# A change to a kernel

A Trainium2 kernel in raw Bass for eight cores. Each change is traced through the code before it is run; then its result is given, and at the end why.

## The inputs

From the reference program:

~~~python
kernel_name = 'mk_decoder_preln_d2_seqx_r8_c76c82'
~~~

The reference program's inputs, by name, type and shape, before any split over the cores:

~~~text
x: float32 [4, 256, 256]
ctx_512: float32 [4, 1601, 64]
L0_attn_W_qkvz: float32 [256, 12288]
L0_attn_W_ba: float32 [256, 64]
L0_attn_conv_w: float32 [8192, 4]
L0_attn_dt_bias: float32 [32]
L0_attn_A_log: float32 [32]
L0_attn_norm_weight: float32 [128]
L0_attn_W_out: float32 [4096, 256]
L0_xattn_Wq: float32 [2048, 256]
L0_xattn_w_kc_q: float32 [16, 128, 192]
L0_xattn_w_kc_kv: float32 [16, 128, 64]
L0_xattn_W_qr: float32 [16, 192, 64]
L0_xattn_W_kr: float32 [16, 64, 64]
L0_xattn_Wo: float32 [256, 2048]
L0_ffn_w_gate: float32 [1024, 256]
L0_ffn_w_up: float32 [1024, 256]
L0_ffn_w_down: float32 [256, 1024]
L1_attn_Wq: float32 [256, 256]
L1_attn_Wk: float32 [64, 256]
L1_attn_Wv: float32 [64, 256]
L1_attn_Wp: float32 [256, 256]
L1_xattn_Wq: float32 [256, 256]
L1_xattn_Wkv_expand: float32 [512, 64]
L1_xattn_Wout: float32 [256, 256]
L1_ffn_gate_weight: float32 [64, 256]
L1_ffn_w_gate: float32 [64, 256, 96]
L1_ffn_w_up: float32 [64, 256, 96]
L1_ffn_w_down: float32 [64, 96, 256]
~~~

## The kernel

This version passes the check below. Parts that the changes do not touch are left out, as marked.

~~~python
import math
from contextlib import ExitStack
import concourse.bass as bass
import concourse.mybir as mybir
F32, BF16 = mybir.dt.float32, mybir.dt.bfloat16
ALU = mybir.AluOpType
ACT = mybir.ActivationFunctionType
AX_X = mybir.AxisListType.X
P = 128
CORES = 8
B, SEQ, D = 4, 256, 256
KD = D // P
C = SEQ // P
# ... lines 14 to 17 left out
class Shared:
# ... lines 19 to 22 left out
        self.ident = self.sb("ident", [P, 4, P])
        self.neghalf = self.sb("neghalf", [P, 16])
        self.sems = []
        self.bank = ctx.enter_context(nc.psum_tensor("bank", [P, 8, BANK], F32))
    def sb(self, name, shape):
        return self.ctx.enter_context(self.nc.sbuf_tensor(name, shape, F32))
# ... lines 29 to 35 left out
def start(nc, m, x, ident4, fetch, fetch_small):
    s_load = m.sem("st_load")
    with nc.Block() as block:
# ... lines 39 to 43 left out
        def _(act):
            act.dma_start(m.ident[:], ident4.rearrange("p (n q) -> p n q", n=4)).then_inc(s_load, 16)
# ... lines 46 to 50 left out
def layer_norm(nc, m, tag, tiles, fetch=None):
# ... lines 52 to 54 left out
    with ExitStack() as tmp:
        def sb(name, shape):
            return tmp.enter_context(nc.sbuf_tensor(f"{tag}_{name}", shape, F32))
# ... lines 58 to 60 left out
        with nc.Block() as block:
# ... lines 62 to 92 left out
            def _(act):
                for j, t in enumerate(tiles):
                    act.wait_ge(s_tr, j + 1)
                    nc.scalar.activation(m.xnT[:, :, P * t:P * t + P],
                                         m.bank[:, t, 0:KD * P].rearrange("p (k n) -> p k n", k=KD),
                                         ACT.Copy).then_inc(s_copied, 1)
# ... lines 99 to 105 left out
AT_V = AT_O + C * D
# ... lines 107 to 121 left out
class LayerNorm:
# ... lines 123 to 138 left out
    def scale(self, dve, t):
# ... lines 140 to 149 left out
    def copy(self, act, t):
        act.wait_ge(self.n.s_tr, self.count[t])
        self.nc.scalar.activation(self.m.xnT[:, :, P * t:P * t + P],
                                  self.m.bank[:, self.banks[t], 0:KD * P].rearrange("p (k n) -> p k n", k=KD),
                                  ACT.Copy).then_inc(self.n.s_done, 1)
# ... lines 155 to 167 left out
HK, GR, HW = 16, 2, P
HV = HK * GR
TAPS = 4
J = 4
ROUNDS = HK // J
NT = J * C
# ... lines 174 to 184 left out
class DeltaGates:
    ROWS = ROUNDS * GR * C * J
    def __init__(self, nc, m, ctx, d, gates):
# ... lines 188 to 190 left out
        def sb(name, shape, dt=F32):
            return ctx.enter_context(nc.sbuf_tensor(f"dg_{name}", shape, dt))
# ... lines 193 to 198 left out
        self.parts = sb("parts", [self.ROWS, 3, P], BF16)
        self.rest = sb("rest", [self.ROWS, 2, P])
# ... lines 201 to 223 left out
    def tensor_rows(self, pe):
        pe.wait_ge(self.s["lay"], C + 1)
        self.nc.tensor.transpose(self.turned, self.lay[:].rearrange("p e c r j -> p (e c r j)"),
                                 self.m.ident[:, 0, :]).then_inc(self.s["turned"], 1)
    def vector(self, dve):
# ... lines 229 to 265 left out
        v.tensor_tensor(self.rest[:, 0], self.turned, self.parts[:, 0], ALU.subtract).then_inc(s["r1"], 1)
        dve.wait_ge(s["r1"], 1)
        v.tensor_copy(self.parts[:, 1], self.rest[:, 0]).then_inc(s["p1"], 1)
        dve.wait_ge(s["p1"], 1)
        v.tensor_tensor(self.parts[:, 2], self.rest[:, 0], self.parts[:, 1], ALU.subtract).then_inc(s["r2"], 1)
# ... lines 271 to 275 left out
    def scalar(self, act):
# ... lines 277 to 282 left out
        a.activation(self.ex[:], self.ab[:], ACT.Exp, scale=-1.0).then_inc(s["ex"], 1)
# ... lines 284 to 286 left out
        a.activation(self.al[:], self.g[:], ACT.Exp, scale=-1.0).then_inc(s["al"], 1)
        act.wait_ge(s["cum"], 1)
        a.activation(self.eg[:], self.cum, ACT.Exp, scale=-1.0).then_inc(s["eg"], 1)
        act.wait_ge(s["turned"], 1)
        a.activation(self.parts[:, 0], self.turned, ACT.Copy).then_inc(s["p0"], 1)
class Count:
    def __init__(self, sem, names):
        self.sem, self.n = sem, len(names)
# ... lines 295 to 298 left out
    def after(self, e, name):
        return e * self.n + self.index[name] + 1 + 2 * self.n
def delta_attention(nc, m, norm, d, pool, fold, norms):
    s_w, s_wz = m.sem("dn_w"), m.sem("dn_wz")
    s_wqk, s_cst, s_cw = m.sem("dn_w_qk"), m.sem("dn_cst"), [m.sem(f"dn_cw{s}") for s in range(2)]
    with ExitStack() as tmp:
        def sb(name, shape):
            return tmp.enter_context(nc.sbuf_tensor(f"dn_{name}", shape, F32))
# ... lines 307 to 324 left out
def delta_rounds(nc, m, d, gates, first_gates, w, wz, cw, constants, s_w, s_wqk, s_wz, s_cw, s_cst, pool, fold, norms):
    GS = [(h, c) for h in range(GR) for c in range(C)]
    SG = [(h, c) for c in range(C) for h in range(GR)]
    TOP = 6
    PR = GR * J // 2
# ... lines 330 to 344 stand in the diff
    TAIL += [("a", g) for g in range(2)]
    TAIL += [("xt", 1, h) for h in range(GR)] + [("a", g) for g in range(2, 4)] + [("out", 2), ("out", 3)]
    ZJ = [("z", q) for q in range(4)]
    SUMS = [("sr",), ("ss",)] + [("a", g) for g in range(4)]
    PROJ = PJ + ZJ + SUMS
    RING = FRONT + LEVEL_JOBS + TAIL
    RING += [("pad", TOP + n) for n in range(-len(RING) % 8)]
    assert len(RING) % 8 == 0
    FOLD_A = dict(enumerate([PJ[0], PJ[2]] + [FILL[l] for l in range(1, TOP)] + [("z", 1)]))
    FOLD_B = dict(enumerate([PJ[3]] + [("pad", l) for l in range(1, TOP)] + [("z", 2), ("sr",), ("z", 3)], 1))
    assert list(FOLD_A) == list(range(fold.PAIRS)) and list(FOLD_B) == list(range(1, fold.STEPS))
    FOLD_READ = {job: (fold.read_a, i + 1) for i, job in FOLD_A.items()}
    FOLD_READ.update((job, (fold.read_b, i)) for i, job in FOLD_B.items())
    EARLY = 2
    V_PROJ = [("conv", ch, i, j) for ch in CH for i in range(1, TAPS) for j in range(J)]
    A_PROJ = [("raw", ch, hf) for ch in CH for hf in range(2)]
    TAP = [("tap", ch) for ch in CH]
    SILU = [("silu", ch) for ch in CH]
# ... lines 363 to 369 stand in the diff
    V += [("t1", TOP, c) for c in range(C)] + ["yd"]
    V += [("u0", h) for h in range(GR)] + [("o0", h) for h in range(GR)] + [("ks", h) for h in range(GR)]
# ... lines 372 to 378 stand in the diff
    A += [(n, c, h) for c in range(C) for n in ("sq", "xt") for h in range(GR)]
    G_AHEAD = ["r", "nk", "rq", "r2", "c2"] + [("ec", g) for g in range(4)]
    G = ["xi"] + [("r", h) for h in range(GR)]
    G += [(n, 0, h) for h in range(GR) for n in ("rp", "xn")]
    G += [("xg", h) for h in range(GR)] + [(n, 1, h) for h in range(GR) for n in ("rp", "xn")]
    MAT = [j for j in RING if j not in PROJ and j[0] != "pad"]
    pj, vj, aj = (Count(m.sem(f"dn_proj_{n}"), s) for n, s in (("pe", PJ + ZJ), ("dve", V_PROJ), ("act", A_PROJ)))
    qj = Count(m.sem("dn_sums_pe"), SUMS)
    pm, vm, am, gm = (Count(m.sem(f"dn_mat_{n}"), s) for n, s in (("pe", MAT), ("dve", V), ("act", A), ("pool", G)))
    zj = Count(m.sem("dn_gate_act"), ZJ)
    gh = Count(m.sem("dn_ahead_act"), AHEAD)
    vh, ph = Count(m.sem("dn_ahead_dve"), V_AHEAD), Count(m.sem("dn_ahead_pool"), G_AHEAD)
    sj, tj = Count(m.sem("dn_silu_act"), SILU), Count(m.sem("dn_tap_act"), TAP)
    s_rows = m.sem("dn_rows_loaded")
    s_pad, s_wo = m.sem("dn_pad"), m.sem("dn_wo")
    nw, masks, swap = constants
    LAST_CONV = V_PROJ[-1]
    def reader(job):
# ... lines 397 to 402 stand in the diff
            return vm, ("x0", job[1])
        if n in ("t1", "x") and job[1] < TOP:
            return vm, job[:3]
        if job[:2] == ("y", TOP - 1):
            return (am if job[2] == 0 else vm), "yd"
        if n == "y":
            return am, job[:3]
        if job[:2] == ("x", TOP):
            return am, ("y", TOP, job[2])
        if n in ("s", "xt"):
            return am, job
# ... lines 414 to 416 left out
    FIRST = dict(zip(PJ + ZJ, [1, 2, 3, 4, 5, 6, 7, 0, 1, 2, 3, 4]))
    def bank_of(job):
        return RING.index(job) % 8
    def bank_in(e, job):
        return FIRST[job] if first(e) else bank_of(job)
    fold.bank_a = {i: bank_of(job) for i, job in FOLD_A.items()}
    fold.bank_b = {i: bank_of(job) for i, job in FOLD_B.items()}
    def rounds(eng, front, project, rest, gates_ahead):
        project(0, 0)
        gates_ahead(0, 0)
        for e in range(ROUNDS):
            front(e, e % 2)
            if not last_round(e):
                project(e + 1, 1 - e % 2)
            rest(e, e % 2)
    def first(e):
        return e == 0
    def last_round(e):
        return e == ROUNDS - 1
    with ExitStack() as tmp:
        def sb(name, shape):
            return tmp.enter_context(nc.sbuf_tensor(f"dn_{name}", shape, F32))
# ... lines 439 to 449 left out
        nk, rq, r2 = sb("nk", [P, NT]), sb("rq", [P, NT]), sb("r2", [P, NT])
# ... lines 451 to 465 left out
        vp = sb("vp", [P, GR, NT, HW])
        kd = sb("kd", [P, GR, J, HW])
# ... lines 468 to 489 left out
        with nc.Block() as block:
            @block.sync
            def _(sp):
                for e in range(ROUNDS):
# ... lines 494 to 499 left out
                    else:
                        sp.wait_ge(pj.sem, pj.after(e - 1, ZJ[-1]))
                        sp.dma_start(wz, d["dn_wz"][e]).then_inc(s_wz, 16)
                    sp.wait_ge(qj.sem, qj.after(e - 1, ("a", 3)))
                    for n in range(3):
                        sp.dma_start(rows[n:n + 1, :], first_gates.parts[4 * J * e:4 * J * e + 4 * J, n, :]).then_inc(s_rows, 16)
                    if not last_round(e):
                        sp.wait_ge(pj.sem, pj.after(e, PJ[-1]))
                        sp.dma_start(w, d["dn_w"][e + 1]).then_inc(s_w, 16)
                    else:
                        sp.wait_ge(pj.sem, pj.after(e, PJ[-1]))
# ... lines 511 to 513 left out
                        sp.wait_ge(qj.sem, qj.after(e, ("sr",)))
                        for i in range(2, fold.SLOTS):
                            fold.load(sp, i)
                    sp.wait_ge(pm.sem, pm.after(e - 1, ("out", 3)))
# ... lines 518 to 522 left out
            def _(pe):
                pe.sem_inc(pj.sem, pj.credit())
                pe.sem_inc(qj.sem, qj.credit())
                pe.sem_inc(pm.sem, pm.credit())
                first_gates.tensor_logits(pe)
                def take(job, e, now):
                    n = RING.index(job)
                    if first(e) and job in PROJ:
                        return FIRST.get(job, n % 8)
                    k, r = n - 8, now
                    if k < 0:
                        k, r = k + len(RING), now - 1
                    while (RING[k] not in FOLD_READ if last_round(r) and RING[k] in PROJ else
                           RING[k][0] == "pad" and not (last_round(r) and RING[k] in FOLD_READ)):
                        k -= 8
                        if k < 0:
                            k, r = k + len(RING), r - 1
                    if last_round(r) and RING[k] in FOLD_READ:
                        pe.wait_ge(*FOLD_READ[RING[k]])
                    elif RING[k] in PROJ:
                        if RING[k][0] == "p":
                            pe.wait_ge(aj.sem, aj.after(r + 1, ("raw",) + RING[k][1:]))
                        elif RING[k][0] == "z":
                            pe.wait_ge(zj.sem, zj.after(r + 1, RING[k]))
                        elif RING[k][0] == "sr":
                            pe.wait_ge(gh.sem, gh.after(r + 1, ("sr",)))
                        elif RING[k][0] == "a":
                            pe.wait_ge(vh.sem, vh.after(r + 1, ("e", RING[k][1])))
                        else:
                            pe.wait_ge(vh.sem, vh.after(r + 1, "ss"))
                    else:
# ... lines 554 to 573 stand in the diff
                    pe.wait_ge(zj.sem, zj.after(0, ZJ[-1]))
                    pe.wait_ge(s_pad, 3)
                    sum_rows(e)
                    sum_columns(e)
                    for g in range(4):
                        decay_rows(e, g)
                def decay_rows(e, g):
                    bank = take(("a", g), e, e - 1)
                    if first(e):
                        for had in [n for n in SUMS[:2 + g] if bank_of(n) == bank]:
                            if had == ("sr",):
                                pe.wait_ge(gh.sem, gh.after(0, had))
                            else:
                                pe.wait_ge(vh.sem, vh.after(0, "ss" if had == ("ss",) else ("e", had[1])))
                    pe.wait_ge(s_rows, 48 * (e + 1))
                    nc.tensor.matmul(m.bank[:, bank, :], ones3[:], rows[:, J * P * g:J * P * g + J * P],
                                     start=True, stop=True).then_inc(qj.sem, 1)
                def sum_rows(e):
                    bank = take(("sr",), e, e - 1)
# ... lines 593 to 596 left out
                    last.then_inc(qj.sem, 1)
                def sum_columns(e):
                    bank = take(("ss",), e, e - 1)
                    pe.wait_ge(gh.sem, gh.after(e, ("sr",)))
# ... lines 601 to 611 stand in the diff
                                first_gates.tensor_sums(pe)
                                first_gates.tensor_rows(pe)
                            for had in [p for p in PJ[:n] if FIRST[p] == bank]:
                                pe.wait_ge(aj.sem, aj.after(0, ("raw",) + had[1:]))
                            if bank == 7:
                                pe.wait_ge(first_gates.s["eg"], 1)
# ... lines 618 to 629 stand in the diff
                    for c in range(C):
                        bank = take(("kk", c), e, e)
                        for j in range(J):
                            last = nc.tensor.matmul(m.bank[:, bank, P * j:P * j + P], k[:, j, P * c:P * c + P],
                                                    k[:, j, P * c:P * c + P], start=True, stop=True)
                        last.then_inc(pm.sem, 1)
                    for c in range(C):
                        bank = take(("qk", c), e, e)
                        for j in range(J):
# ... lines 639 to 648 stand in the diff
                        for j in range(J):
# ... lines 650 to 665 stand in the diff
                        fold.first_products(pe, i, take(FOLD_A[i], e, e))
                    if i in FOLD_B:
                        fold.second_products(pe, i, take(FOLD_B[i], e, e))
                def rest(e, s):
# ... lines 670 to 682 stand in the diff
                        return first_bank
                    def turns(l, c):
                        bank = two_banks(("y", l, c))
                        for i in range(PR):
                            for r in range(2):
                                last = nc.tensor.transpose(m.bank[:, bank + r, N64 * i:N64 * i + N64],
                                                           X[half(r), c, i].rearrange("p t n -> p (t n)"),
                                                           m.ident[half(r), 0, half(r)])
                                if i == PR - 1:
                                    last.then_inc(pm.sem, 1)
                    def t1_products(l, c):
                        bank = two_banks(("t1", l, c))
                        for i in range(PR):
                            for r, t in BLOCKS:
# ... lines 697 to 699 left out
                                if i == PR - 1 and t == 1:
                                    last.then_inc(pm.sem, 1)
                    def x_products(l, c):
                        bank = two_banks(("x", l, c))
                        for i in range(PR):
                            for r, t in BLOCKS:
# ... lines 706 to 708 left out
                                if i == PR - 1 and r == 1:
                                    last.then_inc(pm.sem, 1)
                    def low_products(c):
                        bank = job(("t1", TOP, c))
# ... lines 713 to 717 left out
                        last.then_inc(pm.sem, 1)
                    def high_products(c):
                        bank = two_banks(("x", TOP, c))
                        for i in range(PR):
                            for t in range(2):
# ... lines 723 to 725 left out
                                if i == PR - 1:
                                    last.then_inc(pm.sem, 1)
                    def product(name, lhsT, rhs):
# ... lines 729 to 732 left out
                        last.then_inc(pm.sem, 1)
                    for c in range(C):
                        pe.wait_ge(vm.sem, vm.after(e, ("x0", c)))
                        turns(0, c)
                    for l in range(1, TOP):
                        for c in range(C):
# ... lines 739 to 749 stand in the diff
                            pe.wait_ge(vm.sem, vm.after(e, ("x", l, c)))
                            turns(l, c)
                    for c in range(C):
                        low_products(c)
                    for c in range(C):
                        pe.wait_ge(vm.sem, vm.after(e, ("t1", TOP, c)))
                        pe.wait_ge(am.sem, am.after(e, ("y", TOP - 1, c)))
                        high_products(c)
                    for h in range(GR):
                        pe.wait_ge(am.sem, am.after(e, ("y", TOP, 0)))
                        product(("u0", h), lambda j: full(0, h, j), lambda j: vp[:, h, C * j, :])
                    for h in range(GR):
                        pe.wait_ge(vm.sem, vm.after(e, ("u0", h)))
                        product(("s", h), lambda j: kd[:, h, j, :], lambda j: U[:, h, j, :])
                    for h in range(GR):
                        product(("o0", h), lambda j: AT[:, 2 * h, j, :], lambda j: U[:, h, j, :])
                    for h in range(GR):
                        pe.wait_ge(am.sem, am.after(e, ("s", h)))
# ... lines 768 to 770 left out
                    ahead(("z", 1))
                    if last_round(e):
                        folded(TOP + 1)
                    for h in range(GR):
                        pe.wait_ge(gm.sem, gm.after(e, ("r", h)))
                        pe.wait_ge(am.sem, am.after(e, ("y", TOP, 1)))
                        pe.wait_ge(vm.sem, vm.after(e, "yd"))
                        product(("u1", h), lambda j: full(1, h, j), lambda j: R[:, h, j, :])
                    ahead(("z", 2))
                    if last_round(e):
                        folded(TOP + 2)
# ... lines 782 to 784 left out
                    if not last_round(e):
                        sum_rows(e + 1)
                    pe.wait_ge(s_wo, e * 16 + 16)
                    for c in range(C):
                        for h in range(GR):
                            bank = job(("xt", c, h))
                            pe.wait_ge(gm.sem, gm.after(e, ("xn", c, h)))
                            for j in range(J):
                                last = nc.tensor.transpose(m.bank[:, bank, P * j:P * j + P], xn[:, 2 * h + c, j, :],
                                                           m.ident[:, 0, :])
                            last.then_inc(pm.sem, 1)
                        if c == 0 and not last_round(e):
                            ahead(("z", 3))
# ... lines 798 to 803 stand in the diff
                            for a in range(2):
                                for h in range(GR):
                                    j = 2 * n + a
# ... lines 807 to 816 stand in the diff
            @block.scalar
            def _(act):
                act.sem_inc(aj.sem, aj.credit())
                act.sem_inc(am.sem, am.credit())
# ... lines 821 to 826 left out
                def gate(e, s, n):
                    act.wait_ge(pj.sem, pj.after(e, ("z", n)))
# ... lines 829 to 832 left out
                def gates_ahead(e, s):
# ... lines 834 to 846 left out
                def sums(e):
                    act.wait_ge(qj.sem, qj.after(e, ("sr",)))
                    nc.scalar.activation(srow, m.bank[:, bank_of(("sr",)), :], ACT.Copy).then_inc(gh.sem, 1)
                def raw_copy(e, ch, hf):
                    act.wait_ge(vj.sem, vj.after(e - 1, ("conv", ch, TAPS - 1, J - 1)))
                    act.wait_ge(pj.sem, pj.after(e, ("p", ch, hf)))
                    nc.scalar.activation(raw[:, ch, 2 * hf:2 * hf + 2, TAPS - 1:],
                                         m.bank[:, bank_in(e, ("p", ch, hf)), :].rearrange("p (j t) -> p j t", j=2),
                                         ACT.Copy).then_inc(aj.sem, 1)
                def first_tap(e, s, ch):
                    if ch == 0:
                        act.wait_ge(s_cw[s], (e - s) * 8 + 16)
                        act.wait_ge(pm.sem, pm.after(e - 2, ("qs", GR - 1)))
                    act.wait_ge(aj.sem, aj.after(e, ("raw", ch, 1)))
                    for j in range(J):
# ... lines 862 to 867 stand in the diff
                            raw_copy(e, ch, hf)
                        first_tap(e, s, ch)
                        if ch >= EARLY:
                            silu(e, s, ch - EARLY)
                def rest(e, s):
                    def bank(name):
                        act.wait_ge(pm.sem, pm.after(e, name))
                        return four(bank_of(name))
                    def pair_of(name):
                        act.wait_ge(pm.sem, pm.after(e, name + (1,)))
                        return pair(bank_of(name + (0,)))
                    act.wait_ge(s_pad, 4)
                    def scaled_gates(tiles):
                        act.wait_ge(ph.sem, ph.after(e, "rq"))
                        act.wait_ge(zj.sem, zj.after(e, ZJ[-1]))
                        for n in tiles:
                            zz = z[s][:, n].rearrange("p h n -> p (h n)")
                            last = nc.scalar.activation(zz, zz, ACT.Copy, scale=rq[:, n:n + 1])
                        return last
                    more = not last_round(e)
                    if not more:
                        act.wait_ge(pj.sem, pj.after(e, ZJ[-1]))
                        for i in range(2):
                            fold.copy_first(act, i)
                    for l in range(TOP):
                        if not more and l:
                            fold.copy_first(act, l + 1)
                        elif more and l in FILL:
                            if FILL[l][0] == "p":
                                raw_copy(e + 1, *FILL[l][1:])
                            else:
                                gate(e + 1, 1 - s, FILL[l][1])
                        for c in range(C):
                            src = pair_of(("y", l, c))
                            if l < TOP - 1:
                                nc.scalar.activation(Y[:, c], src, ACT.Copy).then_inc(am.sem, 1)
                            else:
                                nc.scalar.activation(Y[:, c, 1], src[:, 1], ACT.Copy).then_inc(am.sem, 1)
# ... lines 906 to 909 left out
                        if l == 3:
                            scaled_gates(range(NT // 2, NT)).then_inc(am.sem, 1)
# ... lines 912 to 918 left out
                    last.then_inc(am.sem, 1)
                    for c in range(C):
                        src = pair_of(("x", TOP, c))
                        nc.scalar.activation(Yf[half(0), c, :, :, half(1)].rearrange("p m t n -> p t m n"), src[half(0)],
                                             ACT.Copy, scale=-1.0).then_inc(am.sem, 1)
                    if more:
                        silu(e + 1, 1 - s, 1)
                    for h in range(GR):
                        nc.scalar.activation(S[:, h], bank(("s", h)), ACT.Copy).then_inc(am.sem, 1)
                    def ahead(n):
                        if not last_round(e):
                            gate(e + 1, 1 - s, n)
                    def square(c, h):
                        nc.scalar.activation(sqx[:, 2 * h + c], xg[:, h, c::C, :], ACT.Square).then_inc(am.sem, 1)
# ... lines 933 to 937 left out
                    def turned(c):
                        for h in range(GR):
                            nc.scalar.activation(xT[:, 2 * h + c], bank(("xt", c, h)), ACT.Copy,
                                                 scale=nw[:, 0:1]).then_inc(am.sem, 1)
                    ahead(1)
                    ahead(2)
# ... lines 944 to 950 left out
                        square(1, h)
                    ahead(3)
                    if more:
                        silu(e + 1, 1 - s, 2)
# ... lines 955 to 961 stand in the diff
            @block.gpsimd
            def _(pool):
                t = nc.gpsimd
                t.memset(raw[:, :, :, 0:TAPS - 1], 0.0).then_inc(s_pad, 1)
# ... lines 966 to 972 left out
                pool.sem_inc(ph.sem, ph.credit())
                pool.wait_ge(s_cst, 48)
                def scaled_decays(e):
                    beta = gates[:, e, 0]
                    pool.wait_ge(vh.sem, vh.after(e, "ss"))
                    t.tensor_tensor(rr[:], ssv[:], m.neghalf[:].rearrange("p (a t) -> p a t", a=2), ALU.pow).then_inc(ph.sem, 1)
                    pool.wait_ge(ph.sem, ph.after(e, "r"))
                    pool.wait_ge(vm.sem, vm.after(e - 1, ("u1", GR - 1)))
                    t.tensor_tensor(nk[:], ssv[:, 1], rr[:, 1], ALU.mult).then_inc(ph.sem, 1)
                    t.tensor_scalar(rq[:], rr[:, 0], float(HW) ** -0.5, None, ALU.mult).then_inc(ph.sem, 1)
                    t.tensor_tensor(r2[:], rr[:, 1], rr[:, 1], ALU.mult).then_inc(ph.sem, 1)
                    pool.wait_ge(ph.sem, ph.after(e, "r2"))
                    t.tensor_tensor(c2[:], beta, r2[:].unsqueeze(2).to_broadcast([P, NT, GR]), ALU.mult).then_inc(ph.sem, 1)
                    pool.wait_ge(ph.sem, ph.after(e, "c2"))
                    for g, (h, c) in enumerate(SG):
                        pool.wait_ge(vh.sem, vh.after(e, ("e", g)))
                        at = 2 * h + c
                        t.tensor_tensor(Ec[:, at], E[:, at], cols(c2[:, c::C, h]), ALU.mult).then_inc(ph.sem, 1)
                def front(e, s):
                    pool.wait_ge(pm.sem, pm.after(e - 1, ("xt", 1, GR - 1)))
                    pool.wait_ge(pm.sem, pm.after(e - 1, ("out", 3)))
                    x = X.rearrange("p c m t n -> p (c m t) n")
                    t.tensor_copy(x, eye.unsqueeze(1).to_broadcast([P, 2 * C * PR, N64])).then_inc(gm.sem, 1)
                def rest(e, s):
                    for h in range(GR):
                        pool.wait_ge(vm.sem, vm.after(e, ("ks", h)))
                        t.tensor_tensor(R[:, h], vp[:, h, 1::C, :], ks[:, h], ALU.subtract).then_inc(gm.sem, 1)
# ... lines 1000 to 1006 left out
                    for h in range(GR):
                        pool.wait_ge(vm.sem, vm.after(e, ("o1", h)))
                        pool.wait_ge(am.sem, am.after(e, "zs"))
# ... lines 1010 to 1018 left out
            def _(dve):
# ... lines 1020 to 1037 left out
                def project(e, s):
                    dve.wait_ge(s_cw[s], (e - s) * 8 + 16)
                    if first(e):
                        half_taps(e, s, range(24))
                def source(e, name):
                    dve.wait_ge(pm.sem, pm.after(e, name))
                    return four(bank_of(name))
                def front(e, s):
# ... lines 1046 to 1049 left out
                    def triangle(c):
                        src = bank(("kk", c))
                        for h in range(GR):
                            dve.wait_ge(ph.sem, ph.after(e, ("ec", SG.index((h, c)))))
# ... lines 1054 to 1061 left out
                    for c in range(C):
                        triangle(c)
                    for c in range(C):
                        src = bank(("qk", c))
# ... lines 1066 to 1081 stand in the diff
                    dve.wait_ge(qj.sem, qj.after(e, ("ss",)))
                    sums = m.bank[:, n, :].rearrange("p (b i x) -> p i b x", b=4, i=4)[:, :, :, 0]
                    t.tensor_scalar(ssv[:].rearrange("p a t -> p (a t)").rearrange("p (i b) -> p i b", i=4), sums, 1e-6, None,
                                    ALU.add).then_inc(vh.sem, 1)
                def decays(e, numbers):
                    dve.wait_ge(ph.sem, ph.after(e - 1, ("ec", 3)))
                    for g in numbers:
                        h, c = SG[g]
                        dve.wait_ge(qj.sem, qj.after(e, ("a", g)))
                        src = m.bank[:, bank_of(("a", g)), :]
                        t.tensor_tensor_scan(E[:, 2 * h + c].rearrange("p j n -> p (j n)"), src,
                                             m.ident[:].rearrange("p j n -> p (j n)"), 0.0, ALU.mult,
                                             ALU.add).then_inc(vh.sem, 1)
                def gates_ahead(e, s):
                    norms(e)
                    decays(e, range(4))
                def rest(e, s):
# ... lines 1099 to 1101 left out
                    def ahead(*numbers, folded=()):
                        if not last_round(e):
                            half_taps(e + 1, 1 - s, numbers)
                        else:
                            for i in folded:
                                fold.copy_second(dve, i)
                    if last_round(e):
                        dve.wait_ge(pm.sem, pm.after(e - 1, ("qs", GR - 1)))
                        fold.copy_second(dve, 1)
                    def pair_of(name):
                        dve.wait_ge(pm.sem, pm.after(e, name + (1,)))
# ... lines 1113 to 1115 left out
                            t.tensor_tensor(T1[:, c], pair_of(("t1", l, c)),
                                            masks[:, l, :].unsqueeze(1).unsqueeze(1).to_broadcast([P, 2, PR, N64]),
                                            ALU.mult).then_inc(vm.sem, 1)
# ... lines 1119 to 1124 left out
                    for c in range(C):
                        dve.wait_ge(pm.sem, pm.after(e, ("t1", TOP, c)))
                        t.tensor_copy(T6[:, c], m.bank[:, bank_of(("t1", TOP, c)), 0:PR * N64].rearrange("p (m n) -> p m n", m=PR)
                                      ).then_inc(vm.sem, 1)
                    dve.wait_ge(am.sem, am.after(e, ("y", TOP - 1, 1)))
# ... lines 1130 to 1137 left out
                    for h in range(GR):
                        dve.wait_ge(am.sem, am.after(e, "zs"))
# ... lines 1140 to 1149 left out
                    for h in range(GR):
                        dve.wait_ge(am.sem, am.after(e, ("sq", 0, h)))
# ... lines 1152 to 1159 left out
                    for h in range(GR):
                        dve.wait_ge(am.sem, am.after(e, ("sq", 1, h)))
# ... lines 1162 to 1165 left out
                    for n in range(4):
# ... lines 1167 to 1169 left out
                        dve.wait_ge(pm.sem, pm.after(e, ("out", n)))
                        dve.wait_ge(vm.sem, vm.after(e, ("x+", n - 1)) if n % 2 else vm.after(e - 1, ("x+", n + 1)))
                        t.tensor_tensor(tile, m.bank[:, bank_of(("out", n)), 0:D], tile, ALU.add).then_inc(vm.sem, 1)
# ... lines 1173 to 1182 left out
class LatentFold:
# ... lines 1184 to 1238 left out
    def copy_first(self, act, i):
        nc, bank = self.nc, self.m.bank
# ... lines 1241 to 1247 left out
        nc.scalar.activation(self.wouts[:, i, :], bank[:, n, 4 * L:4 * L + D], ACT.Copy).then_inc(self.read_a, 1)
    def copy_second(self, dve, i):
        t, bank = self.nc.vector, self.m.bank
# ... lines 1251 to 1259 left out
def latent_attention(nc, m, d, pool, fold, room, nxt):
# ... lines 1261 to 1281 left out
    parts = {}
# ... lines 1283 to 1285 left out
        parts[name] = room.part(at, *dims)
# ... lines 1287 to 1300 left out
    def tensor(pe):
# ... lines 1302 to 1330 left out
        def transposes(v):
# ... lines 1332 to 1334 left out
            nc.tensor.transpose(m.bank[0:LAST, 4, 0:P], prob[:, v % 2, P * (LT - 1):LEN],
                                m.ident[:, 0, :]).then_inc(s_tr, 1)
# ... lines 1337 to 1397 left out
    def scalar(act):
        for n in range(PAIRS):
            if n == PAIRS // 2:
                act.wait_ge(s_kt, 1)
                nc.scalar.activation(rot[0:L, HALF:LEN], rot[L:2 * L, HALF:LEN], ACT.Copy).then_inc(s_kh, 1)
            act.wait_ge(s_q, n + 1)
            nc.scalar.activation(q2[:, 2 * n:2 * n + 2, :],
                                 m.bank[:, 4 + n % 2, :].rearrange("p (h n) -> p h n", h=2),
                                 ACT.Copy).then_inc(s_qc, 1)
        def copy(v, n):
            act.wait_ge(s_tr, 4 * v + n + 2)
            nc.scalar.activation(PT[:, v // PER % 2, 4 * n:4 * n + 4, P * (v % PER):P * (v % PER) + P],
                                 m.bank[:, 4 + (n + 1) % 3, :].rearrange("p (a t) -> p a t", a=4),
                                 ACT.Copy).then_inc(s_pa, 1)
        for u in range(UNITS + 1):
# ... lines 1413 to 1429 left out
            if u > PER and u % PER == 0:
                p = u // PER - 2
                act.wait_ge(s_pv, p + 1)
                nc.scalar.activation(cT[:, p, :], m.bank[:, 7, 0:SEQ], ACT.Copy).then_inc(s_ctc, 1)
        for t in range(C):
            act.wait_ge(s_pv, PAIRS + t)
            nc.scalar.activation(cT[:, PAIRS - 1, P * t:P * t + P], m.bank[:, END_BANKS[t], P * t:P * t + P],
                                 ACT.Copy).then_inc(s_ctc, 1)
# ... lines 1438 to 1586 left out
G, GH, HD = 4, 4, 16
WIDE_HD = 32
# ... lines 1589 to 1597 left out
class ContextKeys:
    def __init__(self, nc, ctx, weights):
# ... lines 1600 to 1602 left out
        self.V = ctx.enter_context(nc.sbuf_tensor("ctx_V", [P, C, self.VH, WIDE_HD], F32))
        self.zero, self.projected, self.copied = (nc.alloc_semaphore(name=f"ctx_{n}") for n in ("zero", "projected", "copied"))
    def project(self, nc, m, pe):
        W = self.weights.held
        pe.wait_ge(self.weights.loaded, 16 * len(self.weights.names))
        for g in range(G):
            last = nc.tensor.matmul(m.bank[:, g // 2, SEQ * (g % 2):SEQ * (g % 2) + SEQ], W["wk"][:, g, 0, 0, :],
                                    W["ctxT"][:, 0, :], start=True, stop=True)
        for c in range(C):
            last = nc.tensor.matmul(m.bank[:, 2, D * c:D * c + D], W["ctxT"][:, 0, P * c:P * c + P], W["wv"][:, 0, :],
                                    start=True, stop=True)
        last.then_inc(self.projected, 1)
    def copy_keys(self, nc, m, act):
        act.wait_ge(self.projected, 1)
        for half in range(2):
            nc.scalar.activation(self.kT[:, 2 * half:2 * half + 2, :],
                                 m.bank[:, half, :].rearrange("p (g t) -> p g t", g=2), ACT.Copy).then_inc(self.copied, 1)
    def copy_values(self, nc, m, act):
        act.wait_ge(self.zero, 1)
        nc.scalar.activation(self.V[:, :, :, 0:HD], m.bank[:, 2, :].rearrange("p (c h n) -> p c h n", c=C, n=HD),
                             ACT.Copy).then_inc(self.copied, 1)
def causal_attention(nc, m, tag, weights, mask, mask_loaded, context, keys_of, room, norm, nxt):
# ... lines 1625 to 1628 left out
    VH = wv.shape[2] // HD
# ... lines 1630 to 1636 left out
    V = keys_of.V if context else room.part(AT_V, C, VH, WIDE_HD)
# ... lines 1638 to 1651 left out
    def zeros():
        nc.gpsimd.memset(V[:, :, :, HD:WIDE_HD], 0.0).then_inc(s_zero, 1)
        nc.gpsimd.memset(keys_of.V[:, :, :, HD:WIDE_HD], 0.0).then_inc(keys_of.zero, 1)
# ... lines 1655 to 1740 left out
    def scalar(act):
        if context:
            act.wait_ge(s_q, 1)
            nc.scalar.activation(qT[:], queries(0), ACT.Copy).then_inc(s_qs, 1)
        else:
            act.wait_ge(s_zero, 1)
            act.wait_ge(s_v, 1)
            nc.scalar.activation(V[:, :, :, 0:HD], m.bank[:, 7, 0:C * VH * HD].rearrange("p (c h n) -> p c h n", c=C, h=VH),
                                 ACT.Copy).then_inc(s_vc, 1)
# ... lines 1750 to 1755 left out
        def turned(g):
# ... lines 1757 to 1759 left out
            nc.scalar.activation(PT[:, g % 2, 0], m.bank[:, 4, :].rearrange("p (r t) -> p r t", r=GH),
                                 ACT.Copy).then_inc(s_pa, 1)
        def context_of(g):
            act.wait_ge(s_pv, g + 1)
            nc.scalar.activation(OT[:, g, :], m.bank[:, BANK_OF[g], 0:P], ACT.Copy).then_inc(s_otc, 1)
# ... lines 1765 to 1828 left out
EXPERTS, TOP, EW = 64, 8, 96
# ... lines 1830 to 1861 left out
def experts(nc, m, w, room, norm, out, s_out):
# ... lines 1863 to 1867 left out
    parts = {}
# ... lines 1869 to 1871 left out
        parts[name] = room.part(at, *dims)
        at += math.prod(dims)
    assert at <= AT_PT
    weight, lg, rest, sel, ex, em, top, tot, rec, sg, wg, h, hT = parts.values()
# ... lines 1876 to 1922 left out
    def scalar(act):
        act.wait_ge(s_sub, 1)
        nc.scalar.activation(ex[:], ex[:], ACT.Exp).then_inc(s_exp, 1)
        for e in range(STEPS + 1):
# ... lines 1927 to 1932 left out
            if e:
# ... lines 1934 to 1937 left out
                nc.scalar.activation(hT[:, v % 2], m.bank[:, 4 + v % 2, 0:GW].rearrange("p (c t) -> p c t", c=HT),
                                     ACT.Copy).then_inc(s_htc, 1)
# ... lines 1940 to 1948 left out
    def vector(dve):
# ... lines 1950 to 1955 left out
        nc.vector.match_replace(rest[:], top[:], lg[:], NEG).then_inc(s_rep, 1)
        dve.wait_ge(s_rep, 1)
        nc.vector.tensor_tensor(sel[:], rest[:], lg[:], ALU.not_equal).then_inc(s_sel, 1)
# ... lines 1959 to 2145 left out
~~~

## The check

Each version is built for the chip and then run in the instruction-level simulator with its race detector on. The run must end, and the outputs must be finite and agree with the reference within bounds. A version can fail by a data race, a semaphore race, a deadlock, NaN or inf, wrong values, a read of memory that it has not written, or a refusal by the build. The simulator fills memory that was never written with NaN and refuses most reads of bytes that still belong to an earlier tile.

## Change 1, to the kernel above

~~~diff
--- before.py
+++ after.py
@@ -330,15 +330,16 @@
     BLOCKS = [(r, t) for r in range(2) for t in range(2)]
     CH = range(2 + GR)
     NCH = len(CH)
-    FRONT = [("kk", c) for c in range(C)] + [("qk", c) for c in range(C)] + [("k",)]
+    FRONT = [("kk", c) for c in range(C)] + [("qk", c) for c in range(C)]
+    V_ACT = 2
     def two(*name):
         return [name + (c, bank) for c in range(C) for bank in range(2)]
     PJ = [("p", ch, hf) for ch in CH for hf in range(2)]
-    FRONT += [("v", g) for g in range(4)] + [("n", c) for c in range(C)] + PJ[:2] + [("pad", 0)] + PJ[2:4]
+    FRONT += [("v", g) for g in range(4)] + [("k",), PJ[0], ("n", 0), PJ[1], ("n", 1), PJ[2], PJ[3], ("pad", 0)]
     FILL = dict(zip(range(1, TOP), PJ[4:] + [("z", 0)]))
     LEVEL_JOBS = two("y", 0)
     for l in range(1, TOP):
-        LEVEL_JOBS += two("t1", l) + two("x", l) + [FILL[l], ("pad", l)] + two("y", l)
+        LEVEL_JOBS += two("t1", l) + [FILL[l], ("pad", l)] + two("x", l) + two("y", l)
     LEVEL_JOBS += [("t1", TOP, c) for c in range(C)] + two("x", TOP)
     TAIL = [(n, h) for n in ("u0", "s", "o0", "ks", "qs") for h in range(GR)] + [("z", 1), ("u1", 0), ("u1", 1), ("z", 2)]
     TAIL += [("o1", 0), ("o1", 1), ("sr",)] + [("xt", 0, h) for h in range(GR)] + [("z", 3), ("ss",), ("out", 0), ("out", 1)]
@@ -363,7 +364,7 @@
     AHEAD = [("sq", a) for a in range(2)] + [("sr",)]
     V = [n for c in range(C) for n in [("n", h, c) for h in range(GR)] + [("w0", c)]]
     V += [("a", h, c) for c in range(C) for h in range(GR)]
-    V += [("x0", c) for c in range(C)] + [("kd", h) for h in range(GR)] + [("v", g) for g in range(4)]
+    V += [("x0", 0)] + [("kd", h) for h in range(GR)] + [("x0", 1)] + [("v", g) for g in range(V_ACT, 4)]
     V_AHEAD = ["ss"] + [("e", g) for g in range(4)]
     for l in range(1, TOP):
         V += [("t1", l, c) for c in range(C)] + [("x", l, c) for c in range(C)]
@@ -372,7 +373,7 @@
     V += [("qs", h) for h in range(GR)] + [(n, 0, h) for h in range(GR) for n in ("r2", "ms")]
     V += [("u1", h) for h in range(GR)] + [("o1", h) for h in range(GR)]
     V += [(n, 1, h) for h in range(GR) for n in ("r2", "ms")] + [("x+", q) for q in range(4)]
-    A = [("y", l, c) for l in range(TOP) for c in range(C)]
+    A = [("v", g) for g in range(V_ACT)] + [("y", l, c) for l in range(TOP) for c in range(C)]
     A.insert(A.index(("y", 4, 0)), "zs")
     A += ["yd"]
     A += [("y", TOP, c) for c in range(C)] + [("s", h) for h in range(GR)]
@@ -397,6 +398,8 @@
         n = job[0]
         if n == "k":
             return vm, ("kd", 1)
+        if n == "v" and job[1] < V_ACT:
+            return am, job
         if n in ("kk", "qk"):
             return vm, ("n" if n == "kk" else "a", GR - 1, job[1])
         if n == "n":
@@ -554,20 +557,21 @@
                         c_, step = reader(RING[k])
                         pe.wait_ge(c_.sem, c_.after(r, step))
                     return n % 8
-                def gate_job(e, s, job):
+                def gate_job(e, s, job, parts=range(C)):
                     if first(e):
                         for had in [p for p in PJ if FIRST[p] == FIRST[job]]:
                             pe.wait_ge(aj.sem, aj.after(0, ("raw",) + had[1:]))
                         for had in [z for z in ZJ[:job[1]] if FIRST[z] == FIRST[job]]:
                             pe.wait_ge(zj.sem, zj.after(0, had))
                     pe.wait_ge(s_wz, e * 16 + 16)
-                    bank = take(job, e, e - 1)
-                    for c in range(C):
+                    bank = take(job, e, e - 1) if 0 in parts else bank_of(job)
+                    for c in parts:
                         for k in range(KD):
                             last = nc.tensor.matmul(m.bank[:, bank, ZW * c:ZW * c + ZW],
                                                     m.xnT[:, k, P * c:P * c + P], wz[:, k, job[1], :],
                                                     start=(k == 0), stop=(k == KD - 1))
-                    last.then_inc(pj.sem, 1)
+                    if C - 1 in parts:
+                        last.then_inc(pj.sem, 1)
                 def gates_ahead(e, s):
                     for job in ZJ:
                         gate_job(e, s, job)
@@ -601,11 +605,11 @@
                     for i in range(4):
                         last = nc.tensor.transpose(m.bank[:, bank, P * i:P * i + P], srow[:, P * i:P * i + P], m.ident[:, 0, :])
                     last.then_inc(qj.sem, 1)
-                def project(e, jobs):
+                def project(e, jobs, parts=range(2)):
                     if not first(e):
                         pe.wait_ge(s_w, e * 16 + 16)
                     for n, job in ((PJ.index(p), p) for p in jobs):
-                        bank = take(job, e, e - 1)
+                        bank = take(job, e, e - 1) if 0 in parts else bank_of(job)
                         if first(e):
                             pe.wait_ge(s_wqk if job[1] < 2 else s_w, 16)
                             if n == 3:
@@ -618,12 +622,13 @@
                             if bank == 0:
                                 pe.wait_ge(first_gates.s["r1"], 1)
                         _, ch, hf = job
-                        for a in range(2):
+                        for a in parts:
                             for k in range(KD):
                                 last = nc.tensor.matmul(m.bank[:, bank, SEQ * a:SEQ * a + SEQ],
                                                         w[:, k, 2 * hf + a, HW * ch:HW * ch + HW], m.xnT[:, k, :],
                                                         start=(k == 0), stop=(k == KD - 1))
-                        last.then_inc(pj.sem, 1)
+                        if 1 in parts:
+                            last.then_inc(pj.sem, 1)
                 def front(e, s):
                     q, k = ct[s][:, 0], ct[s][:, 1]
                     pe.wait_ge(sj.sem, sj.after(e, ("silu", 1)))
@@ -639,10 +644,6 @@
                             last = nc.tensor.matmul(m.bank[:, bank, P * j:P * j + P], k[:, j, P * c:P * c + P],
                                                     q[:, j, P * c:P * c + P], start=True, stop=True)
                         last.then_inc(pm.sem, 1)
-                    bank = take(("k",), e, e)
-                    for j in range(J):
-                        last = nc.tensor.transpose(m.bank[:, bank, P * j:P * j + P], k[:, j, 0:P], m.ident[:, 0, :])
-                    last.then_inc(pm.sem, 1)
                     for g, (h, c) in enumerate(GS):
                         bank = take(("v", g), e, e)
                         pe.wait_ge(sj.sem, sj.after(e, ("silu", 2 + h)))
@@ -650,16 +651,23 @@
                             last = nc.tensor.transpose(m.bank[:, bank, P * j:P * j + P],
                                                        ct[s][:, 2 + h, j, P * c:P * c + P], m.ident[:, 0, :])
                         last.then_inc(pm.sem, 1)
-                    for c in range(C):
+                    bank = take(("k",), e, e)
+                    for j in range(J):
+                        last = nc.tensor.transpose(m.bank[:, bank, P * j:P * j + P], k[:, j, 0:P], m.ident[:, 0, :])
+                    last.then_inc(pm.sem, 1)
+                    def swapped(c):
                         bank = take(("n", c), e, e)
                         pe.wait_ge(vm.sem, vm.after(e, ("w0", c)))
                         nc.tensor.matmul(m.bank[:, bank, 0:2 * PR * 32], swap[:], w0[:, c].rearrange("p m n -> p (m n)"),
                                          start=True, stop=True).then_inc(pm.sem, 1)
+                    for c in range(C):
+                        if not last_round(e):
+                            project(e + 1, PJ[c:c + 1])
+                        else:
+                            folded(c)
+                        swapped(c)
                     if not last_round(e):
-                        project(e + 1, PJ[:4])
-                    else:
-                        folded(0)
-                        folded(1)
+                        project(e + 1, PJ[2:4])
                 def folded(i):
                     e = ROUNDS - 1
                     if i in FOLD_A:
@@ -670,13 +678,13 @@
                     q, k = ct[s][:, 0], ct[s][:, 1]
                     def job(name):
                         return take(name, e, e)
-                    def ahead(name):
+                    def ahead(name, parts=range(2)):
                         if last_round(e):
                             return
                         if name[0] == "p":
-                            project(e + 1, [name])
+                            project(e + 1, [name], parts)
                         else:
-                            gate_job(e + 1, 1 - s, name)
+                            gate_job(e + 1, 1 - s, name, parts)
                     def two_banks(name):
                         first_bank = job(name + (0,))
                         assert job(name + (1,)) == first_bank + 1
@@ -739,11 +747,12 @@
                             if l > 1:
                                 pe.wait_ge(vm.sem, vm.after(e, ("x", l - 1, c)))
                             t1_products(l, c)
+                        ahead(FILL[l], [0])
                         for c in range(C):
                             pe.wait_ge(vm.sem, vm.after(e, ("t1", l, c)))
                             pe.wait_ge(am.sem, am.after(e, ("y", l - 1, c)))
                             x_products(l, c)
-                        ahead(FILL[l])
+                        ahead(FILL[l], [1])
                         if last_round(e):
                             folded(l + 1)
                         for c in range(C):
@@ -798,6 +807,9 @@
                             sum_columns(e + 1)
                         elif c == 0:
                             folded(TOP + 3)
+                        elif not last_round(e):
+                            for g in range(2, 4):
+                                decay_rows(e + 1, g)
                         for n in range(2):
                             bank = job(("out", 2 * c + n))
                             pe.wait_ge(am.sem, am.after(e, ("xt", c, GR - 1)))
@@ -807,10 +819,9 @@
                                     last = nc.tensor.matmul(m.bank[:, bank, 0:D], xT[:, 2 * h + c, j, :], wo[:, j, h, :],
                                                             start=(a == 0 and h == 0), stop=(a == 1 and h == GR - 1))
                             last.then_inc(pm.sem, 1)
-                        if not last_round(e):
-                            if c == 0:
-                                for g in range(4):
-                                    decay_rows(e + 1, g)
+                        if c == 0 and not last_round(e):
+                            for g in range(2):
+                                decay_rows(e + 1, g)
                 rounds(pe, front, lambda e, s: project(e, PJ if first(e) else []), rest, gates_ahead)
                 for t in range(C):
                     nxt.turn(pe, t)
@@ -862,6 +873,14 @@
                         last = nc.scalar.activation(ct[s][:, ch, j], raw[:, ch, j, 0:SEQ], ACT.Copy,
                                                     scale=cw[s][:, j, ch, 0:1])
                     last.then_inc(tj.sem, 1)
+                def values(e):
+                    act.wait_ge(ph.sem, ph.after(e, "nk"))
+                    for g, (h, c) in list(enumerate(GS))[:V_ACT]:
+                        act.wait_ge(pm.sem, pm.after(e, ("v", g)))
+                        for j in range(J):
+                            last = nc.scalar.activation(vp[:, h, C * j + c, :], m.bank[:, bank_of(("v", g)), P * j:P * j + P],
+                                                        ACT.Copy, scale=nk[:, C * j + c:C * j + c + 1])
+                        last.then_inc(am.sem, 1)
                 def project(e, s):
                     for ch in CH if first(e) else CH[:EARLY]:
                         for hf in range(2):
@@ -955,7 +974,7 @@
                     turned(1)
                     if more:
                         silu(e + 1, 1 - s, 3)
-                rounds(act, lambda e, s: None, project, rest, gates_ahead)
+                rounds(act, lambda e, s: values(e), project, rest, gates_ahead)
                 for t in range(C):
                     nxt.copy(act, t)
                 nxt.wait(act, C - 1)
@@ -1066,16 +1085,18 @@
                         for h in range(GR):
                             t.tensor_tensor(AT[:, 2 * h + c], src, E[:, 2 * h + c], ALU.mult).then_inc(vm.sem, 1)
                     dve.wait_ge(gm.sem, gm.after(e, "xi"))
-                    for c in range(C):
+                    def swapped(c):
                         dve.wait_ge(pm.sem, pm.after(e, ("n", c)))
                         x = X[:, c].rearrange("p m t n -> p (m t) n")[:, :, 0::2]
                         src = m.bank[:, bank_of(("n", c)), 0:2 * PR * 32].rearrange("p (m n) -> p m n", n=32)
                         t.tensor_tensor(x, x, src, ALU.subtract).then_inc(vm.sem, 1)
+                    swapped(0)
                     src = bank(("k",))
                     for h in range(GR):
                         t.tensor_tensor(kd[:, h], src, E[:, 2 * h, :, P - 1:P].to_broadcast([P, 4, P]),
                                         ALU.mult).then_inc(vm.sem, 1)
-                    for g, (h, c) in enumerate(GS):
+                    swapped(1)
+                    for g, (h, c) in list(enumerate(GS))[V_ACT:]:
                         t.tensor_tensor(vp[:, h, c::C, :], bank(("v", g)), cols(nk[:, c::C]), ALU.mult).then_inc(vm.sem, 1)
                 def norms(e):
                     n = bank_of(("ss",))
~~~

### Trace

1. Hunks in order.
- FRONT: ("k",) and PJ[0..3] move among the n jobs. V_ACT = 2. FILL[l] and its pad move between t1 and x.
- V: x0, kd, x0, then only v2 and v3. A gains v0 and v1 at its head. reader sends v0 and v1 to am.
- gate_job and project gain `parts`, with one take and one increment split over two calls.
- PE front: k after v, and swapped(c) interleaved with project or folded. ahead(FILL[l]) is split around x_products.
- PE tail: decay_rows 2 and 3 move after the xt of c = 1.
- ACT: new values(e) writes vp from banks v0 and v1, scaled by nk.
- DVE: swapped(0), kd, swapped(1), then v2 and v3.

2. Ring positions. FRONT is kk 0,1; qk 2,3; v0..v3 4..7; k 8; p00 9; n0 10; p01 11; n1 12; p10 13; p11 14; pad 15. y at level 0 is 16..19. Each level has 4+1+1+4+4 = 14 entries. Level 1 has t1 at 20..23, FILL 24, pad 25, x 26..29 and y 30..33. Every pair starts on an even position, so the two_banks assertion holds. Levels end at 89, t1/x TOP is 90..95, TAIL is 96..126, and one pad makes 128. The assertion on % 8 holds.

3. Does PE increment pm in MAT order? Front issues kk, qk, v, k, n0, n1, which is the ring order without PROJ. The tail now issues a0, a1, xt1, a2, a3, out2, out3, matching `TAIL += [("xt", 1, h) ...] + [("a", g) for g in range(2, 4)] + ...`. SUMS order stays sr, ss, a0..a3. The counts agree.

4. Split projections. At level 1, `ahead(FILL[l], [0])` takes position 24 and writes the first half; `ahead(FILL[l], [1])` uses bank_of, also bank 0, and increments. x_products between them use banks 2..5. The second half's start=True clears the bank's bits, but by the Trainium skill's PSUM page not its data, and the first half's accumulation is already complete. For z, `C - 1 in parts` is 1, so the increment also occurs once. Calls use e+1, so `first` is false there. This closes.

5. values(e) on ACT. It waits `ph.after(e, "nk")` and `pm.after(e, ("v", g))`, then writes vp[:, 0, C*j+c, :] for c = 0, 1 and increments am once per g. A has v0 and v1 first, and `rounds(act, lambda e, s: values(e), ...)` runs before that round's y copies, so the count order agrees. PSUM source, SBUF destination and a [P,1] scale are legal ACT operands.

6. Who reads those vp bytes? PE's u0 waits `am.after(e, ("y", TOP, 0))`, later in A than v1. Pool's R waits vm for ks, which depends on a later PE product. For overwriting, the earlier round's u0 reads precede the v transpose on PE, and Pool's R increments gm, which PE waits on before u1. nk is rewritten only after `vm.after(e - 1, ("u1", GR - 1))`, behind the earlier use. This closes.

7. Front for a middle round, e = 1. k at 8 waits the reader of kk0. p00 at 9 waits kk1's reader, ("n",1,1). n0 at 10 waits qk0's reader, ("a",1,0). p01 at 11 waits qk1's reader. n1 at 12 waits v0's reader on am. All of those precede x0 on DVE, or are on ACT behind v. Then `project(e + 1, PJ[2:4])` takes 13 (v1, am) and 14 (v2, vm), after n1 has been issued. DVE can pass swapped(1) and reach v2. No cycle appears, and e = 0 and e = 2 have the same form.

8. Last round, e = 3. Front runs `folded(c)` and then `swapped(c)`. folded(0) has FOLD_A[0] = PJ[0], position 9; FOLD_B starts at 1. It waits kk1's reader, which closes, and n0 follows. For c = 1, folded(1) runs first: FOLD_A[1] = PJ[2] at 13 waits v1 on am, which ACT supplies. Then `if i in FOLD_B` gives FOLD_B[1] = PJ[3] = ("p",1,1), position 14.

9. What does take wait for at 14? k = 14 - 8 = 6 and r = 3. RING[6] = ("v",2) is neither PROJ nor pad, so the while loop does not step back and the final else calls reader. The new line covers only `job[1] < V_ACT`, and 2 is not below 2. reader's last lines, 414 to 416, are left out. Yet the only consumer of bank 6 is DVE's vp multiplication, and ("v",2) is a name in V alone, not in A. The wait that guards the bank is therefore vm.after(3, ("v",2)).

10. Can DVE reach v2 before n1? DVE's order is `swapped(0)`, kd, `swapped(1)`, then `list(enumerate(GS))[V_ACT:]`. swapped(1) waits `pm.after(e, ("n", 1))`. n1 is the last FRONT name in MAT, and pm cannot reach its count before n1's own increment. PE issues n1 in `swapped(1)`, after folded(1) in program order. Therefore PE waits for DVE's v2, and DVE waits for PE's n1.

11. Could another increment release either side? vm is raised by V's steps. In V, ("x0",1) stands before ("v",2), so the count for v2 needs both x0 1 and v2, each behind DVE's blocked wait. pm is raised by PE's matrix jobs, and PE is blocked. Credits only add the two initial rounds that `after` includes as 2 * self.n. The before version issued both n jobs before `folded(0)` and `folded(1)`, so it had no such cycle.

12. Remaining places: later folded calls keep positions where pads and FILLs sit behind t1. decay_rows 2 and 3 take 123 and 124, whose predecessors z3 at 115 and ss at 116 were already issued. Nothing earlier than the front of round 3 shows a fault.

13. Weighing: the cycle of steps 8 to 11 is met on every schedule in the last round, whatever the timing. Rounds 0 to 2 show no unordered access. The forecast is a hang: PE in folded(1) waits for ("v",2) and DVE waits for ("n",1). The one unseen part is the end of reader, where only vm carries that name.

Verdict before the run: it deadlocks (chance of passing: 4 in 100).

### Result

The version deadlocked.

~~~text
DeadlockException: Deadlock detected!
simulate(): machine quiescent with 16 timeline(s) still parked — deadlock:
  Core 0: PE waits for DVE, DVE waits for PE.
  Core 0: PE is stuck at I-2933 (EventSemaphore, just before kernel.py:1248): dn_
~~~

## Trying a fix

Steps 8 to 11 found this fault. The message's PE and DVE waiting on each other are `folded(1)` and `swapped(1)`; I-2933 is PE's wait. Line 1248 is likely in `second_products`, the left-out body called after take at 14. The message is cut after dn_.

~~~diff
--- before.py
+++ after.py
@@ -664,9 +664,11 @@
                         if not last_round(e):
                             project(e + 1, PJ[c:c + 1])
-                        else:
-                            folded(c)
+                        elif c == 0:
+                            folded(0)
                         swapped(c)
                     if not last_round(e):
                         project(e + 1, PJ[2:4])
+                    else:
+                        folded(1)
                 def folded(i):
                     e = ROUNDS - 1
~~~

PE now issues n1 at 12 before `folded(1)` takes 13 and 14, so DVE passes `swapped(1)` and can reach ("v", 2). n1 itself needs only v0 on ACT, whose values(e) runs first. No count or ring position changes, and rounds 0 to 2 stay as they were. Later levels put FILL and its pad before y of c = 1, which waits for `copy_first` and `copy_second`; the DVE placement of the latter is left out, and is the main remaining risk. Chance of passing: 87 in 100.

The patched version passed the check.

The run confirms that the deadlock is gone and that no second fault shows in the simulator; the patched version was not run on a chip. The patch cures the fault. It gives up placing the two fold jobs of `folded(1)`, at 13 and 14, between n0 and n1 in the last round. The forecast's "n1 itself needs only v0 on ACT" is false: `swapped` also waits for ("w0", c) from DVE. Placing line 1248 in `second_products` was a guess at left-out lines.

## Why change 1 failed

The rule comes from the code: each engine's stream runs in order, so a job that claims a ring bank must not stand before another job for which that bank's reader waits, itself or behind an earlier wait in its own stream. Before the change, PE issued both n jobs ahead of `folded(0)` and `folded(1)`, so the same wait for the reader of v2 was harmless. A chip would hang the same way (not run).

The trace in hindsight. The forecast was right, by the right cause. Steps 8 to 11 decided it.

The end of `reader` was left out, so step 9 rested on v2 standing only in V; the result agrees. The patched version keeps the split projections and `values`, and the simulator finds no fault in either.

To carry over. When a job that claims a ring bank is moved ahead of another on an in-order engine, recompute its predecessor in the last-round branch too, and check that the predecessor's reader does not wait, itself or behind an earlier wait in its stream, for the job just overtaken.
